# A change to a kernel

A Trainium2 kernel in raw Bass. Each change is traced through the code before it is run; then its result is given, and at the end why.

## The inputs

From the reference program:

~~~python
kernel_name = 'mk_xattn_seq_d4_seqx_r4_f4b385'
~~~

The reference program's inputs, by name, type and shape:

~~~text
x: float32 [8, 112, 256]
ctx_768: float32 [8, 375, 192]
mask_BxS_bf0: bool [8, 112]
mask_BxS2_bf0: bool [8, 375]
L0_xattn_Wq1: float32 [256, 1024]
L0_xattn_Wk1: float32 [256, 1024]
L0_xattn_Wv1: float32 [256, 1024]
L0_xattn_Wo1: float32 [1024, 256]
L0_xattn_bo1: float32 [256]
L0_xattn_Wq2: float32 [256, 1024]
L0_xattn_Wk2: float32 [192, 1024]
L0_xattn_Wv2: float32 [192, 1024]
L0_xattn_Wo2: float32 [1024, 256]
L0_xattn_bo2: float32 [256]
L0_xattn_Wp: float32 [256, 2048]
L0_xattn_bp: float32 [2048]
L0_xattn_Wf: float32 [1024, 256]
L0_xattn_bf: float32 [256]
L0_xattn_g1: float32 [256]
L0_xattn_b1: float32 [256]
L0_xattn_g2: float32 [256]
L0_xattn_b2: float32 [256]
L0_xattn_g3: float32 [256]
L0_xattn_b3: float32 [256]
L1_xattn_wq1: float32 [256, 1024]
L1_xattn_wk1: float32 [256, 1024]
L1_xattn_wv1: float32 [256, 1024]
L1_xattn_wo1: float32 [1024, 256]
L1_xattn_bo1: float32 [256]
L1_xattn_wq2: float32 [256, 1024]
L1_xattn_wk2: float32 [192, 1024]
L1_xattn_wv2: float32 [192, 1024]
L1_xattn_wo2: float32 [1024, 256]
L1_xattn_bo2: float32 [256]
L1_xattn_w_ff1: float32 [256, 2048]
L1_xattn_b_ff1: float32 [2048]
L1_xattn_w_ff2: float32 [1024, 256]
L1_xattn_b_ff2: float32 [256]
L1_xattn_ln1_g: float32 [256]
L1_xattn_ln1_b: float32 [256]
L1_xattn_ln2_g: float32 [256]
L1_xattn_ln2_b: float32 [256]
L1_xattn_ln3_g: float32 [256]
L1_xattn_ln3_b: float32 [256]
L2_xattn_Wq: float32 [256, 1024]
L2_xattn_Wk: float32 [192, 1024]
L2_xattn_Wv: float32 [192, 1024]
L2_xattn_Wo: float32 [1024, 256]
L2_xattn_bo: float32 [256]
L2_xattn_gamma: float32 [256]
L2_xattn_beta: float32 [256]
L3_xattn_ln1_w: float32 [256]
L3_xattn_ln1_b: float32 [256]
L3_xattn_qkv_w: float32 [256, 768]
L3_xattn_qkv_b: float32 [768]
L3_xattn_proj_w: float32 [256, 256]
L3_xattn_proj_b: float32 [256]
L3_xattn_ln2_w: float32 [256]
L3_xattn_ln2_b: float32 [256]
L3_xattn_q_w: float32 [256, 256]
L3_xattn_q_b: float32 [256]
L3_xattn_k_w: float32 [192, 256]
L3_xattn_k_b: float32 [256]
L3_xattn_v_w: float32 [192, 256]
L3_xattn_v_b: float32 [256]
L3_xattn_out_w: float32 [256, 256]
L3_xattn_out_b: float32 [256]
L3_xattn_ln3_w: float32 [256]
L3_xattn_ln3_b: float32 [256]
L3_xattn_mlp1_w: float32 [256, 1024]
L3_xattn_mlp1_b: float32 [1024]
L3_xattn_mlp2_w: float32 [1024, 256]
L3_xattn_mlp2_b: float32 [256]
~~~

## The kernel

This version passes the check below. Parts that the changes do not touch are left out, as marked.

~~~python
from collections import namedtuple
from contextlib import ExitStack
import numpy as np
import concourse.bass as bass
from concourse import mybir
B, T, C = 8, 112, 256
S2, E = 375, 192
SP = S2 + 1
KM = S2 // 3
H = 16
PAIR = 2 * T
NPAIR = B // 2
CHUNK = 4 * T
EPS = 1e-5
MASKED = -1e38
LAG_T, LAG_A = 2, 3
FOLLOW_STEP = .4
WO_AFTER, LNH_AFTER, LNT_AFTER = 1.1, 2.5, 3.1
NP_, WQ = 4, 512
Stage = namedtuple("Stage", "i self_ small ln res q k v o items loop_items end_items qscale escale nscale")
def make_stages():
    W = 1024
    L0s = dict(i=0, self_=True, small=False, ln=0, res=0, q=(0, 0, W), k=(1, 0, W), v=(2, 0, W), o=(3, 0, C),
               loop_items=((5, 4), (6, 5)), end_items=((4, 0), (7, 1)), qscale=0.125, escale=1.0, nscale=1.0)
    L0c = dict(i=1, self_=False, small=False, ln=1, res=1, q=(0, 0, W), k=(4, 0, W), v=(5, 0, W), o=(1, 0, C),
               loop_items=((8, 2), (9, 3)), end_items=((10, 0),), qscale=0.125, escale=1.0, nscale=1.0)
    L1s = dict(i=2, self_=True, small=False, ln=3, res=3, q=(4, 0, W), k=(5, 0, W), v=(1, 0, W), o=(2, 0, C),
               loop_items=((16, 0), (17, 3)), end_items=((15, 4), (18, 5)), qscale=0.125, escale=1.0, nscale=1.0)
    L1c = dict(i=3, self_=False, small=False, ln=4, res=4, q=(4, 0, W), k=(0, 0, W), v=(3, 0, W), o=(5, 0, C),
               loop_items=((19, 1), (20, 2)), end_items=((21, 4),), qscale=0.125, escale=1.0, nscale=1.0)
    L2c = dict(i=4, self_=False, small=False, ln=6, res=6, q=(0, 0, W), k=(3, 0, W), v=(5, 0, W), o=(1, 0, C),
               loop_items=((26, 2), (27, 4)), end_items=(), qscale=1.0, escale=1.0, nscale=0.125)
    L3s = dict(i=5, self_=True, small=True, ln=7, res=7, q=(2, 0, W), k=(2, 512, W), v=(4, 0, 512), o=(4, 1024, C),
               loop_items=((29, 3), (28, 0)), end_items=(), qscale=1.0, escale=0.25, nscale=1.0)
    L3c = dict(i=6, self_=False, small=True, ln=8, res=8, q=(0, 0, 512), k=(3, 0, 512), v=(3, 1024, 512),
               o=(0, 1024, C), loop_items=((30, 5), (31, 1)), end_items=(), qscale=1.0, escale=0.25, nscale=1.0)
    return [Stage(items=None, **s) for s in (L0s, L0c, L1s, L1c, L2c, L3s, L3c)]
FF = namedtuple("FF", "value gate out ln res bias act early late")
FFS = {
    1: FF(2, 3, 0, 2, 2, 0, "erf", ((11, 4), (12, 5), (13, 1)), (14, 2)),
    3: FF(1, 2, 4, 5, 5, 16, "tanh", ((22, 0), (23, 3), (24, 5)), (25, 1)),
    6: FF(None, 5, 1, 9, 9, 32, "erf", (), None),
}
FIRST_ITEMS = ((0, 0), (1, 1), (2, 2), (3, 3))
FIRST_CHUNKS = 12
N_LN = 10
Ev = namedtuple("Ev", "kind st a b par batch n seg prev", defaults=(None,) * 7)
def affine(c0, c1=0):
    return (c0, c1)
def at(c, p, plus=0):
    return c[0] + plus + c[1] * p if c[1] else c[0] + plus
DONE_KINDS = {"q": "q_lo", "k": "k_lo", "v": "v_ready", "wo": "x_ready", "ff2": "x_ready", "lnt": "hT_ready",
              "ffg": "gelu_ready", "ffa": "hid_ready"}
class Shape:
    def __init__(self, st):
        self.G = 4 if st.self_ else 1
        self.NU = H // self.G
        self.HPT = 4 if st.small else 2
        self.NT = H // self.HPT
        self.M = 32 if st.small else 64
        self.keys = T if st.self_ else S2
        self.KT = 1 if st.self_ else 3
        self.krows = T if st.self_ else KM
        self.VH = H * self.M // 512
        self.NV = self.VH * self.KT
        self.NO = 1 if st.small else 2
def build_schedule():
    stages = make_stages()
    shapes = [Shape(s) for s in stages]
    base = {"u": [0], "k": [0], "q": [0], "v": [0], "a": [0], "m": [0]}
    for s, sh in zip(stages, shapes):
        base["u"].append(base["u"][-1] + B * sh.NU)
        base["k"].append(base["k"][-1] + sh.NT * (NPAIR if s.self_ else B))
        base["q"].append(base["q"][-1] + sh.NT * NPAIR)
        base["v"].append(base["v"][-1] + sh.NV * B)
        base["a"].append(base["a"][-1] + sh.NO * B)
        base["m"].append(base["m"][-1] + (B if s.small else 0))
    def kv_pieces(st, tb, tp, with_k, with_q):
        sh = shapes[st.i]
        qs = [Ev("q", st, a=t, batch=tp) for t in range(sh.NT)] if with_q else []
        ks = [Ev("k", st, a=t, batch=tp if st.self_ else tb) for t in range(sh.NT)] if with_k else []
        vs = [Ev("v", st, a=hf, b=m, batch=tb) for hf in range(sh.VH) for m in range(sh.KT)]
        return qs, ks, vs
    def pair_events(st, last):
        sh = shapes[st.i]
        out = []
        def put(time, kind, **kw):
            out.append((time, Ev(kind, st, **kw)))
        for par in range(2):
            t0 = par * sh.NU
            me, nxt, nxt_pair = affine(par, 2), affine(par + 1, 2), affine(1, 1)
            for u in range(sh.NU):
                put(t0 + u, "scores", a=u, par=par, batch=me)
                put(t0 + u + 1, "norm", a=u, par=par, batch=me)
                put(t0 + u + LAG_T + .4, "trans", a=u, par=par, batch=me)
                put(t0 + u + LAG_A + .8, "av", a=u, par=par, batch=me)
                per = sh.NU // sh.NO
                if u % per == per - 1:
                    put(t0 + u + LAG_A + .85, "ao", a=u // per, par=par, batch=me)
            end = t0 + sh.NU - 1 + LAG_A
            put(end + 1 + WO_AFTER, "wo", a=st.res, b=st.res < N_LN - 1, par=par, batch=me)
            put(end + 1 + LNH_AFTER, "lnh", a=st.res + 1, par=par, batch=me)
            put(end + 1 + LNT_AFTER, "lnt", a=st.res + 1, par=par, batch=me)
            if st.i == 0:
                put(t0 + 1.5, "ctx", par=par, batch=me)
            if not (last and par == 1):
                put(t0 + (LAG_A - 2 if st.self_ else LAG_A + 3), "src", par=par, batch=nxt)
                if st.small:
                    put(t0 + sh.NU / 2, "mask", par=par + 1, batch=nxt)
                if st.self_:
                    for hf in range(sh.VH):
                        put(t0 + LAG_A + .2 + .4 * hf, "v", a=hf, b=0, par=par, batch=nxt)
                else:
                    for t in range(sh.NT):
                        ready = (t + 1) * sh.HPT - 1 + .2
                        at_ = max(ready, LAG_A + 4.2 + t) if sh.NT == 8 else ready
                        put(t0 + at_, "k", a=t, par=par, batch=nxt)
                    for m in range(sh.KT):
                        if st.small:
                            put(t0 + 8.6 + 2 * m, "v", a=0, b=m, par=par, batch=nxt)
                        else:
                            put(t0 + LAG_A + 9.6 + 1.5 * m, "v", a=0, b=m, par=par, batch=nxt)
                            put(end + .9 + m, "v", a=1, b=m, par=par, batch=nxt)
            if par == 1 and not last:
                for t in range(sh.NT):
                    if not st.self_:
                        put(t0 + (t + 1) * sh.HPT - 1 + .6, "q", a=t, par=par, batch=nxt_pair)
                    else:
                        step = 1 if st.small else .75
                        put(t0 + .2 + step * t, "q", a=t, par=par, batch=nxt_pair)
                        put(t0 + .55 + step * t, "k", a=t, par=par, batch=nxt_pair)
        for n, (i, slot) in enumerate(st.loop_items):
            put(sh.NU / 4 + n * sh.NU / 2, "w", a=i, b=slot, par=0, batch=affine(0, 1))
        if last:
            n = len(st.end_items) * 4
            for m, (i, slot) in enumerate((i, c) for i in st.end_items for c in range(4)):
                put(LAG_A + 1 + m * (2 * sh.NU - LAG_A - 2) / n, "w", a=i[0], b=i[1], par=0, batch=affine(slot))
        return out
    segments = []
    def prologue(st):
        qs, ks, vs = kv_pieces(st, affine(0), affine(0), True, True)
        zero = [Ev("zero", st, batch=affine(0))] if st.small and st.self_ else []
        mask = [Ev("mask", st, par=0, batch=affine(0))] if st.small else []
        return zero + mask + [e for pair in zip(qs, ks) for e in pair] + vs
    def in_turn(events, t0=0.0, step=1.0):
        return [(t0 + step * i, e) for i, e in enumerate(events)]
    segs = []
    def load(st, item, slot):
        return [Ev("w", st, a=item, b=slot, batch=affine(c)) for c in range(4)]
    def norm_of(st, group, b):
        return [Ev(kind, st, a=group, par=b % 2, batch=affine(b)) for kind in ("lnh", "lnt")]
    s0 = stages[0]
    qs, ks, vs = kv_pieces(s0, affine(0), affine(0), True, True)
    w_first = [load(s0, i, slot) for i, slot in FIRST_ITEMS]
    ln_first = [Ev("ln0", s0, a=0, par=b, batch=affine(b)) for b in range(2)] + norm_of(s0, 0, 0) + norm_of(s0, 0, 1)
    first = ln_first[:2] + w_first[0][:1] + ln_first[2:4] + w_first[0][1:2] + ln_first[4:] + w_first[0][2:] + w_first[1] + w_first[2]
    first.append(Ev("src", s0, batch=affine(0)))
    first += prologue(s0)
    segs.append((0, 1, in_turn(first)))
    ln_rest = []
    for b in range(2, B):
        t = .25 + (b - 2) * 1.2
        ln_rest.append((t, Ev("ln0", s0, a=0, par=b % 2, batch=affine(b))))
        ln_rest += [(t + .5, norm_of(s0, 0, b)[0]), (t + 1.0, norm_of(s0, 0, b)[1])]
    ln_rest += [(1.2 + c, e) for c, e in enumerate(w_first[3])]
    for st in stages:
        L = 2 * shapes[st.i].NU
        normal = pair_events(st, False)
        now = [(t, e) for t, e in normal if t < L]
        left = [(t - L, e._replace(par=e.par - 2, batch=(e.batch[0] - e.batch[1], e.batch[1]))) for t, e in normal if t >= L]
        segs.append((0, 1, now + (ln_rest if st.i == 0 else [])))
        segs.append((1, 3, now + left))
        final = pair_events(st, True) + left
        after = stages[st.i + 1] if st.i + 1 < len(stages) else None
        follow = prologue(after) if after else []
        qk = [e for e in follow if e.kind in ("q", "k", "zero", "mask")]
        v_first = [e for e in follow if e.kind == "v"]
        src_first = Ev("src", after, batch=affine(0)) if after else None
        bias_next = Ev("bo", st, a=st.res + 2, par=0, batch=affine(0)) if st.res + 2 < N_LN else None
        drain = L + LAG_A + .85
        if bias_next:
            final.append((drain + 5, bias_next))
        if st.i not in FFS:
            final += [(L - .5, src_first)]
            final += in_turn(qk, L + .2, FOLLOW_STEP) + in_turn(v_first, max(drain, L + .2 + FOLLOW_STEP * (len(qk) - 2)), .4)
            segs.append((3, 4, final))
            continue
        ff = FFS[st.i]
        glu = ff.value is not None
        def first_product(c, t0, step):
            out = []
            for t in range(8):
                out.append((t0 + t * step, Ev("ffg", st, a=t, b=c)))
                if glu:
                    out.append((t0 + (t + .5) * step, Ev("ffa", st, a=t, b=c)))
            return out
        def norms(c, t0, step):
            out = []
            if ff.res < N_LN - 1:
                for j in range(4):
                    lnh, lnt = norm_of(st, ff.res + 1, 4 * c + j)
                    out += [(t0 + step * j, lnh), (t0 + step * j + .6 * step, lnt)]
            return out
        final += first_product(0, drain + .02, .8)
        segs.append((3, 4, final))
        ev = []
        for n, (i, slot) in enumerate(ff.early):
            ev += [(n * 3.0 + .6 * c, e) for c, e in enumerate(load(st, i, slot))]
        for c in range(2):
            t0 = 8.0 * c
            ev += [(t0 + .1 + j, Ev("ff2", st, a=ff.res, b=j, par=j % 2, batch=affine(4 * c + j))) for j in range(4)]
            if c == 0:
                ev += first_product(1, t0 + 3.6, .5)
        ev += norms(0, 1.9, 1.0)
        if ff.res + 2 < N_LN:
            ev.append((12.5, Ev("bo", st, a=ff.res + 2, par=0, batch=affine(0))))
        if ff.late:
            ev += [(12.6 + .1 * c, e) for c, e in enumerate(load(st, *ff.late))]
        ev += norms(1, 9.9, 1.0)
        if after:
            ev.append((8.3 if after.self_ else 0.0, src_first))
            ev += in_turn(qk, 12.2, .2) + in_turn(v_first, 12.3 + .2 * len(qk), .2)
        segs.append((3, 4, ev))
    def made_by(e):
        sh = shapes[e.st.i]
        b0, b1 = e.batch or (0, 0)
        if e.kind in ("q", "k"):
            n = affine(base[e.kind][e.st.i] + sh.NT * b0 + e.a + 1, sh.NT * b1)
        elif e.kind == "v":
            n = affine(base["v"][e.st.i] + sh.NV * b0 + e.a * sh.KT + e.b + 1, sh.NV * b1)
        elif e.kind in ("wo", "ff2", "lnt"):
            n = affine(8 * e.a + b0 + 1, b1)
        else:
            n = affine(16 * sorted(FFS).index(e.st.i) + 8 * e.b + e.a + 1)
        return DONE_KINDS[e.kind], n
    n0 = w0 = 0
    item_done = {}
    made = dict.fromkeys(DONE_KINDS.values(), 0)
    held = [None, None]
    for p0, p1, timed in segs:
        events = [e for _, e in sorted(timed, key=lambda x: x[0])]
        times = [t for t, _ in sorted(timed, key=lambda x: x[0])]
        looped = p1 - p0 > 1
        n = sum(e.kind in DONE_KINDS for e in events)
        w = sum(e.kind == "w" for e in events)
        made_here = {k: sum(DONE_KINDS.get(e.kind) == k for e in events) for k in made}
        assert not looped or (n % 2 == 0 and w % 2 == 0)
        ns, ws = (n, w) if looped else (0, 0)
        before = {k: affine(made[k] - made_here[k] * p0 * looped, made_here[k] * looped) for k in made}
        own = [e for e in events if e.kind in DONE_KINDS][-2:] if looped else []
        turn_before = [None, None]
        for k, e in enumerate(own):
            kind, c = made_by(e)
            turn_before[(n0 + k) % 2] = kind, affine(c[0] - c[1], c[1])
        exact = not looped or all(a == b[0] and at(b[1], p0) == a_n for (a, a_n), b in zip(held, turn_before))
        in_bank = [None, None]
        at_n = at_w = 0
        out = []
        for e, time in zip(events, times):
            num = prev = None
            if e.kind in DONE_KINDS:
                num = affine(n0 + at_n - ns * p0, ns)
                bank = num[0] % 2
                if in_bank[bank]:
                    prev = (made_by(in_bank[bank]),)
                elif exact:
                    prev = (turn_before[bank],) if looped else held[bank] and ((held[bank][0], affine(held[bank][1])),)
                elif at_n == 0:
                    prev = tuple(before.items())
                in_bank[bank] = e
                at_n += 1
            free = affine(n0 + at_n - ns * p0, ns)
            if e.kind == "w":
                num = affine(w0 + at_w - ws * p0, ws)
                at_w += 1
                item_done[e.a] = max(item_done.get(e.a, 0), w0 + at_w + ws * (p1 - 1 - p0))
            out.append((time, e._replace(n=num, seg=free, prev=prev)))
        segments.append((p0, p1, out))
        for bank in range(2):
            if in_bank[bank]:
# ... lines 281 to 287 left out
ITEM_OF = {
    0: dict(q=0, k=1, v=2, o=3), 1: dict(q=4, k=5, v=6, o=7), 2: dict(q=11, k=12, v=13, o=14),
    3: dict(q=15, k=16, v=17, o=18), 4: dict(q=22, k=23, v=24, o=25), 5: dict(q=26, k=26, v=27, o=27),
    6: dict(q=28, k=29, v=29, o=28),
}
FF_ITEMS = {1: (8, 9, 10), 3: (19, 20, 21), 6: (None, 30, 31)}
def program(nc, x_in, ctxT, wts, lnp, bo, bff, bsm, mask_s, mask_x, out):
    F32, F32R, I32, U8 = mybir.dt.float32, mybir.dt.float32r, mybir.dt.int32, mybir.dt.uint8
    ACT, ALU, AX = mybir.ActivationFunctionType, mybir.AluOpType, mybir.AxisListType
    stages, shapes, base, segments, item_done = build_schedule()
    with ExitStack() as ctx:
        def sb(name, shape, dt=F32):
            return ctx.enter_context(nc.sbuf_tensor(name, shape, dt))
        def sem(name):
            return ctx.enter_context(nc.semaphore(name))
        x = sb("x", [T, B, C])
        hT_hi, hT_lo = sb("hT_hi", [128, 2, B * T], F32R), sb("hT_lo", [128, 2, B * T], F32R)
        W = sb("W", [128, 6, 2, 2048], F32R)
        wraw = sb("wraw", [128, 2, WQ])
        KS = sb("KS", [128, H, SP], F32R)
        V = sb("V", [128, 3, 1024])
        QH, QL = sb("QH", [128, H, PAIR], F32R), sb("QL", [128, H, PAIR], F32R)
        AOT_hi, AOT_lo = sb("AOT_hi", [128, 8, T], F32R), sb("AOT_lo", [128, 8, T], F32R)
        P = sb("P", [128, NP_, CHUNK])
        PT = sb("PT", [128, 2, CHUNK])
# ... lines 313 to 327 left out
        ctx_split = nc.dram_tensor("ctx_split", [B, 128, 3 * SP], F32).ap()
        def bank(name):
            return ctx.enter_context(nc.psum_tensor(name, [128, 512], F32))
# ... lines 331 to 334 left out
        def raw(e):
            n = e.n[0]
            if n < FIRST_CHUNKS and e.n[1] == 0:
                return n % 4, (wraw[:, n % 4, :] if n % 4 < 2 else
                               P[:, :, :].rearrange("p a n -> p (a n)")[:, (n % 4 - 2) * WQ:(n % 4 - 1) * WQ])
            return n % 2, wraw[:, n % 2, :]
        def raw_count(e):
            n, step = e.n
            if n < FIRST_CHUNKS and step == 0:
                return affine(16 * (n // 4 + 1))
            return affine(16 * ((n - FIRST_CHUNKS) // 2 + 1 + FIRST_CHUNKS // 4), 16 * (step // 2))
# ... lines 346 to 382 left out
        block = ctx.enter_context(nc.Block())
        def unit(e, p, u=None):
            sh = shapes[e.st.i]
            u = e.a if u is None else u
            return at(affine(base["u"][e.st.i] + e.par * sh.NU + u, 2 * sh.NU), p)
        def unit_ring(e, u=None):
            return (e.a if u is None else u) % 4
        def of_batch(e, p, per):
            return at(affine(per * e.batch[0], per * e.batch[1]), p)
        def k_tiles_before(e, p):
            sh = shapes[e.st.i]
            step = sh.NT if e.st.self_ else 2 * sh.NT
            off = 0 if e.st.self_ else e.par * sh.NT
            return at(affine(base["k"][e.st.i] + off, step), p)
        def wait(eng, s, n):
            if type(n) is int and n <= 0:
                return
            eng.wait_ge(s, n)
        def wait_apart(eng, s, n):
            if type(n) is not int:
                n = eng.to_reg(n)
            elif n <= 0:
                return
            eng.wait_ge(const_ready, 1)
            eng.wait_ge(s, n)
        def side(e):
            return e.par % 2
        def v_column(e, parity):
            return 512 * parity if e.st.small and not e.st.self_ else 0
        def bank_of(e):
            return e.n[0] % 2
        def walk(eng, emit, delays={}):
            for p0, p1, timed in segments:
                events = [e for _, e in sorted(timed, key=lambda x: x[0] + delays.get(x[1].kind, 0))]
                if p1 - p0 > 1:
                    with eng.Fori(p0, p1) as p:
                        for e in events:
                            emit(e, p)
                else:
                    for e in events:
                        emit(e, p0)
        def w_view(slot, hl, col, n):
            return W[:, slot, hl, col:col + n]
        def hidden(buf):
            return buf[:, :, :].rearrange("p h n -> p (h n)")[:, 0:8 * CHUNK].rearrange("p (t n) -> p t n", t=8)
        def k_rewritable(e, p):
            st = e.st
            sh = shapes[st.i]
            if e.batch[1] == 0:
                return base["u"][st.i]
            last_unit = (e.a * sh.HPT + sh.HPT - 1) // sh.G
            if e.kind == "q" or st.self_:
                return at(affine(base["u"][st.i] + (2 * e.batch[0] - 1) * sh.NU + last_unit + 1, 2 * sh.NU), p)
            return at(affine(base["u"][st.i] + (e.batch[0] - 1) * sh.NU + last_unit + 1, 2 * sh.NU), p)
        def ff_before(st):
            done = [FFS[i].res for i in FFS if i < st.i]
            return 8 * (max(done) + 1) if done else 0
        def gelu_buf(i):
            return P[:, :, :].rearrange("p a n -> p (a n)")[:, i * CHUNK:(i + 1) * CHUNK]
        @block.sync
        def _(sp):
            sp.dma_start(lnp_sb[:, :, :, :], lnp).then_inc(consts_in, 16)
            sp.dma_start(bff_sb[:, :], bff).then_inc(consts_in, 16)
            sp.dma_start(bsm_sb[:, :, :], bsm).then_inc(consts_in, 16)
            sp.dma_start(x[:, :, :], x_in).then_inc(x_in_sem, 16)
            for i in range(2):
                sp.dma_start(bo_b[:, i, :], bo[i:i + 1, :].broadcast_to([T, C])).then_inc(bo_in, 16)
            def emit(e, p):
                st = e.st
                if e.kind == "w":
                    buf, view = raw(e)
                    wait_apart(sp, w_lo, at(e.n, p, -3 if e.n[0] < FIRST_CHUNKS and not e.n[1] else -1))
                    col = at(affine(e.batch[0] * WQ, e.batch[1] * WQ), p)
                    sp.dma_start(view, wts[e.a, :, bass.ds(col, WQ)]).then_inc(wraw_in[buf], 16)
                elif e.kind == "src":
                    wait_apart(sp, v_ready, base["v"][st.i] + of_batch(e, p, shapes[st.i].NV))
                    sh = shapes[st.i]
                    if st.self_:
                        wait_apart(sp, hT_ready, 8 * st.ln + of_batch(e, p, 1) + 1)
                        sv = src[:, 0:4 * T].bitcast(F32).rearrange("p (a k t) -> p a k t", a=2, k=2)
                        tok = of_batch(e, p, T)
                        sp.dma_start(sv[:, 0, :, :], hT_hi[:, :, bass.ds(tok, T)].bitcast(F32)).then_inc(src_in, 16)
                        sp.dma_start(sv[:, 1, :, :], hT_lo[:, :, bass.ds(tok, T)].bitcast(F32)).then_inc(src_in, 16)
                    else:
                        wait_apart(sp, k_lo, base["k"][st.i] + of_batch(e, p, sh.NT))
                        sp.wait_ge(ctx_out, 16 * (B - 1) if st.i == 1 and e.batch == affine(0) else 16 * B)
                        n = 3 * SP // 2
                        for h in range(2):
                            sp.dma_start(src[:, h * n:(h + 1) * n].bitcast(F32),
                                         ctx_split[bass.ds(of_batch(e, p, 1), 1), :, h * n:(h + 1) * n]
                                         .rearrange("a p n -> (a p) n")).then_inc(src_in, 16)
                elif e.kind == "mask":
                    words = shapes[st.i].keys // 4 if st.self_ else SP // 4
                    wait_apart(sp, maxed, base["u"][st.i] if e.batch[1] == 0 else unit(e, p, -shapes[st.i].NU))
                    msrc = mask_s if st.self_ else mask_x
                    sp.dma_start(mask_words[:, side(e), 0:words],
                                 msrc[bass.ds(of_batch(e, p, 1), 1), :].broadcast_to([T, words])).then_inc(mask_in[side(e)], 16)
                elif e.kind == "ctx":
                    b = of_batch(e, p, 1)
                    wait_apart(sp, ctx_lo, b)
                    wait_apart(sp, ctx_lo2, b)
                    sp.dma_start(craw[:, :, :], ctxT[:, bass.ds(b, 1), :, :].rearrange("p b k t -> p (b k) t")).then_inc(craw_in, 16)
                    wait_apart(sp, ctx_lo, b + 1)
                    wait_apart(sp, ctx_lo2, b + 1)
                    sp.dma_start(ctx_split[bass.ds(b, 1), :, :].rearrange("a p n -> (a p) n"),
                                 cst[:, :, :].rearrange("p a n -> p (a n)")).then_inc(ctx_out, 16)
                if e.kind == "ff2" and st.i == 6:
                    sp.wait_ge(x_ready, 8 * e.a + e.batch[0] + 1)
                    b = e.batch[0]
                    sp.dma_start(out[:, b, :], x[:, b, :]).then_inc(out_done, 16)
                if e.kind == "bo":
                    sp.wait_ge(x_ready, 8 * (e.a - 1))
                    sp.dma_start(bo_b[:, e.a % 2, :], bo[e.a:e.a + 1, :].broadcast_to([T, C])).then_inc(bo_in, 16)
            walk(sp, emit)
            sp.wait_ge(out_done, 16 * B)
        @block.tensor
        def _(pe):
            def mm(o, l, r, first, last):
                return nc.tensor.matmul(o, l, r, start=first, stop=last)
            def accumulate(o, passes):
                for i, (l, r) in enumerate(passes):
                    ins = mm(o, l, r, i == 0, i == len(passes) - 1)
                return ins
            done = {"q_lo": q_lo, "k_lo": k_lo, "v_ready": v_ready, "x_ready": x_ready, "hT_ready": hT_ready,
                    "gelu_ready": gelu_ready, "hid_ready": hid_ready}
            def piece_start(e, p):
                for name, n in e.prev or ():
                    if n != affine(0):
                        wait(pe, done[name], at(n, p))
            seen = set()
            def weights_ready(item):
                if item not in seen:
                    seen.add(item)
                    pe.wait_ge(w_lo, item_done[item])
            pe.wait_ge(const_ready, 1)
            def emit(e, p):
                st = e.st
                sh = shapes[st.i]
                if e.kind in ("q", "k") and (e.kind == "q" or st.self_):
                    role = st.q if e.kind == "q" else st.k
                    weights_ready(ITEM_OF[st.i][e.kind])
                    tok = of_batch(e, p, PAIR)
                    wait(pe, hT_ready, 8 * st.ln + of_batch(e, p, 2) + 2)
                    piece_start(e, p)
                    slot, col, ks = role
                    passes = []
                    for k in range(2):
                        hi = w_view(slot, 0, col + k * ks + e.a * 128, 128)
                        lo = w_view(slot, 1, col + k * ks + e.a * 128, 128)
                        ah, al = hT_hi[:, k, bass.ds(tok, PAIR)], hT_lo[:, k, bass.ds(tok, PAIR)]
                        passes += [(hi, ah), (hi, al), (lo, ah)]
                    accumulate(pG[bank_of(e)][:, 0:PAIR], passes).then_inc(pieces, 1)
                elif e.kind == "k":
                    weights_ready(ITEM_OF[st.i]["k"])
                    pe.wait_ge(src_in, 32 * 8 * st.i + of_batch(e, p, 32) + 32)
                    piece_start(e, p)
                    slot, col, ks = st.k
                    wv = [[w_view(slot, hl, col + k * ks + e.a * 128, 128) for hl in range(2)] for k in range(2)]
                    s = [src[:, i * SP:(i + 1) * SP] for i in range(3)]
                    accumulate(pG[bank_of(e)][:, 0:SP],
                               [(wv[0][0], s[0]), (wv[0][0], s[1]), (wv[0][1], s[0]), (wv[1][0], s[2]), (wv[1][1], s[2])]
                               ).then_inc(pieces, 1)
                elif e.kind == "v":
                    weights_ready(ITEM_OF[st.i]["v"])
                    pe.wait_ge(src_in, 32 * 8 * st.i + of_batch(e, p, 32) + 32)
                    piece_start(e, p)
                    slot, col, ks = st.v
                    wv = [[w_view(slot, hl, col + k * ks + e.a * 512, 512) for hl in range(2)] for k in range(2)]
                    if st.self_:
                        a = [[src[:, (hl * 2 + k) * T:(hl * 2 + k + 1) * T] for hl in range(2)] for k in range(2)]
# ... lines 553 to 559 left out
                elif e.kind == "scores":
                    U = unit(e, p)
# ... lines 562 to 579 left out
                elif e.kind == "trans":
                    U = unit(e, p)
# ... lines 582 to 587 left out
                elif e.kind == "av":
                    U = unit(e, p)
# ... lines 590 to 592 left out
                    if e.a % per == 0:
                        A = at(affine(base["a"][st.i] + e.par * sh.NO + o, 2 * sh.NO), p)
# ... lines 595 to 597 left out
                    for g in range(sh.G):
# ... lines 599 to 603 left out
                        for m in range(sh.KT):
                            vs = side(e) if st.self_ else m
                            pt = PT[0:sh.krows, e.a % 2, (g + m) * T:(g + m + 1) * T]
                            passes.append((V[0:sh.krows, vs, vc + h * sh.M:vc + (h + 1) * sh.M], pt))
                        ins = accumulate(ob[row:row + sh.M, t * T:(t + 1) * T], passes)
                    ins.then_inc(attended, 1)
                elif e.kind == "wo":
                    weights_ready(ITEM_OF[st.i]["o"])
                    pe.wait_ge(ao_lo, at(affine(base["a"][st.i] + (e.par + 1) * sh.NO, 2 * sh.NO), p))
                    piece_start(e, p)
                    slot, col, ks = st.o
                    passes = []
                    for t in range(sh.NT):
                        hi, lo = w_view(slot, 0, col + t * C, C), w_view(slot, 1, col + t * C, C)
                        passes += [(AOT_hi[:, t, :], hi), (AOT_hi[:, t, :], lo), (AOT_lo[:, t, :], hi)]
                    accumulate(pG[bank_of(e)][0:T, 0:C], passes).then_inc(pieces, 1)
# ... lines 620 to 626 left out
                elif e.kind in ("ffg", "ffa"):
                    ff = FFS[st.i]
                    slot = ff.gate if e.kind == "ffg" else ff.value
                    weights_ready(FF_ITEMS[st.i][1 if e.kind == "ffg" else 0])
                    pe.wait_ge(hT_ready, 8 * ff.ln + 4 * (e.b + 1))
                    piece_start(e, p)
                    passes = []
                    for k in range(2):
                        hi, lo = w_view(slot, 0, k * 1024 + e.a * 128, 128), w_view(slot, 1, k * 1024 + e.a * 128, 128)
                        ah, al = hT_hi[:, k, e.b * CHUNK:(e.b + 1) * CHUNK], hT_lo[:, k, e.b * CHUNK:(e.b + 1) * CHUNK]
                        passes += [(hi, ah), (hi, al), (lo, ah)]
                    accumulate(pG[bank_of(e)][:, 0:CHUNK], passes).then_inc(pieces, 1)
                elif e.kind == "ff2":
                    ff = FFS[st.i]
                    weights_ready(FF_ITEMS[st.i][2])
                    k = sorted(FFS).index(st.i)
# ... lines 643 to 646 left out
                    for t in range(8):
                        a = slice(e.b * T, (e.b + 1) * T)
                        hi, lo = w_view(ff.out, 0, t * C, C), w_view(ff.out, 1, t * C, C)
                        passes += [(gh[:, t, a], hi), (gh[:, t, a], lo), (gl[:, t, a], hi)]
                    accumulate(pG[bank_of(e)][0:T, 0:C], passes).then_inc(pieces, 1)
            walk(pe, emit)
        @block.scalar
        def _(act):
            act.wait_ge(consts_in, 48)
            def emit(e, p):
                st = e.st
                sh = shapes[st.i]
                g = pG[bank_of(e)] if e.n is not None and e.kind != "w" else None
                if e.kind == "q":
                    act.wait_ge(pieces, at(e.n, p, 1))
# ... lines 662 to 664 left out
                    if st.small:
                        act.wait_ge(q_zero, 3)
                        for i in range(4):
                            r = slice(32 * i, 32 * i + 32)
                            ins = act.activation(QH[r, 4 * e.a + i, :], g[r, 0:PAIR], ACT.Identity,
                                                 bias=bsm_sb[r, 0 if st.self_ else 3, e.a:e.a + 1])
                        ins.then_inc(q_hi, 1)
                    else:
                        act.activation(QH[0:64, 2 * e.a, :], g[0:64, 0:PAIR], ACT.Copy, scale=st.qscale)
                        act.activation(QH[64:128, 2 * e.a + 1, :], g[64:128, 0:PAIR], ACT.Copy, scale=st.qscale).then_inc(q_hi, 1)
                        act.activation(QH[0:64, 2 * e.a + 1, :], g[64:128, 0:PAIR], ACT.Copy, scale=st.qscale).then_inc(q_dup, 1)
                elif e.kind == "k":
                    n = PAIR if st.self_ else SP
# ... lines 678 to 681 left out
                    if st.small:
                        act.activation(KS[:, e.a, 0:n], g[:, 0:n], ACT.Identity,
                                       bias=bsm_sb[:, 1 if st.self_ else 4, e.a:e.a + 1]).then_inc(k_hi, 1)
                    else:
                        act.activation(KS[0:64, 2 * e.a, 0:n], g[0:64, 0:n], ACT.Copy)
                        act.activation(KS[64:128, 2 * e.a + 1, 0:n], g[64:128, 0:n], ACT.Copy).then_inc(k_hi, 1)
                elif e.kind == "v":
# ... lines 689 to 694 left out
                    else:
# ... lines 696 to 698 left out
                        wait(act, attended, at(c, p))
                    slot = (e.batch[0] % 2) if st.self_ else e.b
                    col = e.a * 512 + v_column(e, e.batch[0] % 2)
                    act.activation(V[0:sh.krows, slot, col:col + 512], g[0:sh.krows, :], ACT.Copy).then_inc(v_ready, 1)
                elif e.kind == "scores":
                    U = unit(e, p)
# ... lines 705 to 709 left out
                    for i in range(sh.G):
                        n = sh.keys
                        o = P[0:T, unit_ring(e), i * n:(i + 1) * n]
                        s = o if st.small else pS[e.a % 2][0:T, i * n:(i + 1) * n]
                        ins = act.activation(o, s, ACT.Exp, bias=nmax[:, unit_ring(e), i:i + 1], scale=st.escale,
                                             accum_out=rsum[:, unit_ring(e), i:i + 1])
                    ins.then_inc(exped, 1)
                elif e.kind == "trans":
                    U = unit(e, p)
# ... lines 719 to 722 left out
                elif e.kind == "ao":
                    per = sh.NU // sh.NO
                    act.wait_ge(attended, unit(e, p, (e.a + 1) * per - 1) + 1)
                    wait(act, x_ready, 8 * st.res + of_batch(e, p, 1))
                    ob = pO[e.a if sh.NO == 2 else side(e)]
                    if st.small:
                        for t in range(4):
                            ins = act.activation(AOT_hi[:, t, :], ob[:, t * T:(t + 1) * T], ACT.Identity,
                                                 bias=bsm_sb[:, 2 if st.self_ else 5, t:t + 1])
                    else:
                        ins = act.activation(AOT_hi[:, 4 * e.a:4 * e.a + 4, :],
                                             ob[:, 0:4 * T].rearrange("p (t n) -> p t n", t=4), ACT.Copy)
                    ins.then_inc(ao_hi, 1)
                elif e.kind == "lnt":
                    act.wait_ge(pieces, at(e.n, p, 1))
                    for k in range(2):
                        ins = act.activation(hT_hi[:, k, bass.ds(of_batch(e, p, T), T)], g[:, k * T:(k + 1) * T], ACT.Identity,
                                             bias=lnp_sb[:, e.a, 1, k:k + 1], scale=lnp_sb[:, e.a, 0, k:k + 1])
                    ins.then_inc(hT_hi_ready, 1)
                elif e.kind == "ffg":
                    ff = FFS[st.i]
                    N = 16 * sorted(FFS).index(st.i) + 8 * e.b + e.a
                    act.wait_ge(pieces, at(e.n, p, 1))
                    col = ff.bias + e.a + (8 if ff.value is not None else 0)
                    if ff.value is not None:
                        wait(act, hid_ready, N - 1 if N % 16 > 1 else N - N % 16)
                        o = gelu_buf(N % 2)
                        if N % 16 < 2:
                            act.wait_ge(transposed, base["u"][st.i + 1])
                    else:
                        wait(act, hid_lo, N - 1)
                        o = PT[:, N % 2, :]
                        if N % 16 < 2:
                            act.wait_ge(attended, base["u"][st.i + 1])
                    fn = ACT.Gelu if ff.act == "erf" else ACT.Gelu_apprx_tanh
                    act.activation(o, g[:, 0:CHUNK], fn, bias=bff_sb[:, col:col + 1]).then_inc(gelu_ready, 1)
            walk(act, emit, dict(scores=.65, trans=.1, q=.15, k=.15, v=.15, ao=.2, lnt=.2, ffg=.15))
        @block.vector
        def _(dve):
            dve.wait_ge(consts_in, 48)
            dve.wait_ge(const_ready, 1)
            def split_w(e, p):
                buf, view = raw(e)
                dve.wait_ge(wraw_in[buf], at(raw_count(e), p))
                wait(dve, pieces, at(e.seg, p))
                col = at(affine(e.batch[0] * WQ, e.batch[1] * WQ), p)
                dve.tensor_copy(W[:, e.b, 0, bass.ds(col, WQ)], view).then_inc(w_hi, 1)
                if e.n[0] < FIRST_CHUNKS and not e.n[1]:
                    dve.wait_ge(w_hi, e.n[0] + 1)
                    dve.tensor_tensor(W[:, e.b, 1, bass.ds(col, WQ)], view, W[:, e.b, 0, bass.ds(col, WQ)].bitcast(F32),
                                      ALU.subtract).then_inc(w_lo, 1)
            def layer_norm(e, p, group):
                n = 8 * group + of_batch(e, p, 1)
                xb = x[:, bass.ds(of_batch(e, p, 1), 1), :].rearrange("p a n -> p (a n)")
                wait_apart(dve, ln_mv, n)
                if group:
                    wait_apart(dve, x_ready, n - 7)
                dve.bn_stats(bn6[:, :], xb).then_inc(ln_stats, 1)
                wait_apart(dve, ln_stats, n + 1)
                dve.bn_aggr(mv[:, side(e), :], bn6[:, :]).then_inc(ln_mv, 1)
            def residual(e, p, ps):
                r = 8 * e.a + of_batch(e, p, 1)
                xb = x[:, bass.ds(of_batch(e, p, 1), 1), :].rearrange("p a n -> p (a n)")
                dve.wait_ge(bo_in, 16 * (e.a + 1) if e.a else 32)
                wait(dve, x_ready, r)
                dve.tensor_tensor(tmp[0:T, :], ps, bo_b[:, e.a % 2, :], ALU.add).then_inc(res_tmp, 1)
                dve.wait_ge(res_tmp, r + 1)
                dve.tensor_tensor(xb, xb, tmp[0:T, :], ALU.add).then_inc(x_ready, 1)
            def emit(e, p):
                st = e.st
                sh = shapes[st.i]
                isp = e.n is not None and e.kind != "w"
                g = pG[bank_of(e)] if isp else None
                if e.kind == "w":
                    split_w(e, p)
# ... lines 798 to 804 left out
                elif e.kind == "q":
                    Q = at(affine(base["q"][st.i] + sh.NT * e.batch[0] + e.a, sh.NT * e.batch[1]), p)
# ... lines 807 to 814 left out
                    else:
                        D = at(affine(base["q"][st.i] + sh.NT * e.batch[0] + e.a, sh.NT * e.batch[1]), p)
                        dve.wait_ge(q_dup, D + 1)
                        if st.i == 0 and e.batch[1] == 0:
                            dve.wait_ge(q_zero, 1)
                        dve.scalar_tensor_tensor(QL[0:64, 2 * e.a, :], g[0:64, 0:PAIR], st.qscale,
                                                 QH[0:64, 2 * e.a, :].bitcast(F32), ALU.mult, ALU.subtract)
                        dve.scalar_tensor_tensor(QL[64:128, 2 * e.a + 1, :], g[64:128, 0:PAIR], st.qscale,
                                                 QH[64:128, 2 * e.a + 1, :].bitcast(F32), ALU.mult, ALU.subtract)
                        dve.tensor_copy(QH[64:128, 2 * e.a, :], QH[0:64, 2 * e.a, :].bitcast(F32)).then_inc(q_lo, 1)
                elif e.kind == "k":
                    n = PAIR if st.self_ else SP
                    K = at(affine(base["k"][st.i] + sh.NT * e.batch[0] + e.a, sh.NT * e.batch[1]), p)
# ... lines 828 to 835 left out
                elif e.kind == "scores":
                    U = unit(e, p)
# ... lines 838 to 844 left out
                    else:
# ... lines 846 to 860 left out
                        dve.wait_ge(rawmaxed, i + 1)
                        dve.tensor_scalar(nmax[:, r, 0:sh.G], rawmax[:, 0:sh.G], -st.escale, None, ALU.mult).then_inc(maxed, 1)
                elif e.kind == "norm":
                    U = unit(e, p)
# ... lines 865 to 867 left out
                elif e.kind == "ao":
                    A = at(affine(base["a"][st.i] + e.par * sh.NO + e.a, 2 * sh.NO), p)
# ... lines 870 to 906 left out
                elif e.kind in ("ffg", "ffa"):
                    ff = FFS[st.i]
                    if e.kind == "ffg" and ff.value is not None:
                        return
                    k = sorted(FFS).index(st.i)
                    N = 16 * k + 8 * e.b + e.a
                    dve.wait_ge(gelu_ready, N + 1)
                    if ff.value is not None:
                        dve.wait_ge(pieces, at(e.n, p, 1))
                        if e.b == 0 and e.a == 0:
                            dve.wait_ge(attended, base["u"][st.i + 1])
                        col = ff.bias + e.a
                        dve.scalar_tensor_tensor(PT[:, N % 2, :], g[:, 0:CHUNK], bff_sb[:, col:col + 1], gelu_buf(N % 2),
                                                 ALU.add, ALU.mult).then_inc(hid_ready, 1)
# ... lines 921 to 923 left out
                    if e.b == 1 and e.a == 0:
                        dve.wait_ge(x_ready, 8 * ff.res + 4)
                    hid = PT[:, N % 2, :]
                    dve.tensor_copy(hidden(KS)[:, e.a, :], hid).then_inc(hid_hi, 1)
                    dve.wait_ge(hid_hi, N + 1)
                    dve.tensor_tensor(hidden(QH)[:, e.a, :], hid, hidden(KS)[:, e.a, :].bitcast(F32), ALU.subtract).then_inc(hid_lo, 1)
            walk(dve, emit, dict(scores=.3, norm=.35, q=.3, k=.3, ao=.3, wo=.2, lnt=.3, w=.3, ffg=.3, ffa=.3, ff2=.2))
        @block.gpsimd
        def _(pool):
# ... lines 933 to 942 left out
            def rstd_of(e, p, group):
                n = 8 * group + of_batch(e, p, 1)
                wait_apart(pool, ln_mv, n + 1)
                pool.tensor_scalar(ve[:, side(e):side(e) + 1], mv[:, side(e), 1:2], EPS, None, ALU.add).then_inc(ln_ve, 1)
                pool.wait_ge(ln_ve, n + 1)
                pool.tensor_tensor(rstd[:, side(e):side(e) + 1], ve[:, side(e):side(e) + 1], mhalf[:, :], ALU.pow).then_inc(ln_rstd, 1)
            def emit(e, p):
# ... lines 950 to 962 left out
                elif e.kind == "norm":
                    U = unit(e, p)
                    r = unit_ring(e)
                    wait_apart(pool, recip, U + 1)
                    for i in range(sh.G):
                        n = sh.keys
                        o = P[0:T, r, i * n:(i + 1) * n]
                        ins = pool.tensor_scalar(o, o, rinv[:, r, i:i + 1], st.nscale, ALU.mult, ALU.mult)
                    ins.then_inc(normed, 1)
                elif e.kind == "ln0":
# ... lines 973 to 984 left out
                elif e.kind == "mask":
# ... lines 986 to 994 left out
                    else:
                        pool.tensor_scalar(mf, mf, 1.0, 1.0, ALU.mult, ALU.mult).then_inc(mask_ready, 1)
            walk(pool, emit, dict(norm=.4, wo=.5, ff2=.5, w=.3))
def pack_weights(g):
    def k256(w):
        return w.reshape(2, 128, 1024).transpose(1, 0, 2).reshape(128, 2048)
    def k192(w):
        return np.concatenate([w[:128], np.concatenate([w[128:], w[128:]], 0)], 1)
    def o1024(w):
        return w.reshape(8, 128, 256).transpose(1, 0, 2).reshape(128, 2048)
    def pad_heads(w):
        k = w.shape[0]
        return np.concatenate([w.reshape(k, 16, 16), np.zeros((k, 16, 16), w.dtype)], 2).reshape(k, 512)
    def pad_rows(w):
        return np.concatenate([w.reshape(16, 16, 256), np.zeros((16, 16, 256), w.dtype)], 1).reshape(4, 128, 256) \
            .transpose(1, 0, 2).reshape(128, 1024)
    def tiles(w):
        return w.reshape(2, 128, w.shape[1]).transpose(1, 0, 2).reshape(128, 2 * w.shape[1])
    L0, L1, L2, L3 = ("L%d_xattn_" % i for i in range(4))
    qkv = g[L3 + "qkv_w"]
    items = [k256(g[L0 + "Wq1"]), k256(g[L0 + "Wk1"]), k256(g[L0 + "Wv1"]), o1024(g[L0 + "Wo1"]),
             k256(g[L0 + "Wq2"]), k192(g[L0 + "Wk2"]), k192(g[L0 + "Wv2"]), o1024(g[L0 + "Wo2"]),
             k256(g[L0 + "Wp"][:, :1024]), k256(g[L0 + "Wp"][:, 1024:]), o1024(g[L0 + "Wf"]),
# ... lines 1018 to 1025 left out
             k256(g[L3 + "mlp1_w"]), o1024(g[L3 + "mlp2_w"])]
    return np.stack(items)
def kernel(**inputs):
    import concourse.bacc as bacc
    from concourse.bass_utils import run_bass_kernel_spmd
    g = {k: np.asarray(v) for k, v in inputs.items()}
    L0, L1, L2, L3 = ("L%d_xattn_" % i for i in range(4))
    def cols(v):
        return v.reshape(-1, 128).T
    def small(v):
        return cols(np.concatenate([v.reshape(16, 16), np.zeros((16, 16), v.dtype)], 1).reshape(512))
    def words(m):
        m = np.ascontiguousarray(m).view(np.uint8)
        return np.concatenate([m, np.zeros((B, -m.shape[1] % 4), np.uint8)], 1).view(np.int32)
# ... lines 1040 to 1054 left out
    }
    arrays = {k: np.ascontiguousarray(v) for k, v in arrays.items()}
    nc = bacc.Bacc("TRN2", target_bir_lowering=False, num_devices=1, dynamic_dma_scratch_size=1024)
    aps = [nc.dram_tensor(k, v.shape, mybir.dt.from_np(v.dtype), kind="ExternalInput").ap() for k, v in arrays.items()]
    out = nc.dram_tensor("out", (T, B, C), mybir.dt.float32, kind="ExternalOutput").ap()
# ... lines 1060 to 1063 left out
~~~

## The check

Each version is built for the chip and then run in the instruction-level simulator with its race detector on. The run must end, and the outputs must be finite and agree with the reference within bounds. A version can fail by a data race, a semaphore race, a deadlock, NaN or inf, wrong values, a read of memory that it has not written, or a refusal by the build. The simulator fills memory that was never written with NaN and refuses most reads of bytes that still belong to an earlier tile.

## Change 1, to the kernel above

~~~diff
--- before.py
+++ after.py
@@ -17,15 +17,15 @@
 FOLLOW_STEP = .4
 WO_AFTER, LNH_AFTER, LNT_AFTER = 1.1, 2.5, 3.1
 NP_, WQ = 4, 512
-Stage = namedtuple("Stage", "i self_ small ln res q k v o items loop_items end_items qscale escale nscale")
+Stage = namedtuple("Stage", "i self_ small ln res q k v o head_items loop_items end_items qscale escale nscale")
 def make_stages():
     W = 1024
     L0s = dict(i=0, self_=True, small=False, ln=0, res=0, q=(0, 0, W), k=(1, 0, W), v=(2, 0, W), o=(3, 0, C),
-               loop_items=((5, 4), (6, 5)), end_items=((4, 0), (7, 1)), qscale=0.125, escale=1.0, nscale=1.0)
+               loop_items=((5, 4), (6, 5)), end_items=((4, 0),), qscale=0.125, escale=1.0, nscale=1.0)
     L0c = dict(i=1, self_=False, small=False, ln=1, res=1, q=(0, 0, W), k=(4, 0, W), v=(5, 0, W), o=(1, 0, C),
                loop_items=((8, 2), (9, 3)), end_items=((10, 0),), qscale=0.125, escale=1.0, nscale=1.0)
     L1s = dict(i=2, self_=True, small=False, ln=3, res=3, q=(4, 0, W), k=(5, 0, W), v=(1, 0, W), o=(2, 0, C),
-               loop_items=((16, 0), (17, 3)), end_items=((15, 4), (18, 5)), qscale=0.125, escale=1.0, nscale=1.0)
+               loop_items=((16, 0), (17, 3)), end_items=((15, 4),), qscale=0.125, escale=1.0, nscale=1.0)
     L1c = dict(i=3, self_=False, small=False, ln=4, res=4, q=(4, 0, W), k=(0, 0, W), v=(3, 0, W), o=(5, 0, C),
                loop_items=((19, 1), (20, 2)), end_items=((21, 4),), qscale=0.125, escale=1.0, nscale=1.0)
     L2c = dict(i=4, self_=False, small=False, ln=6, res=6, q=(0, 0, W), k=(3, 0, W), v=(5, 0, W), o=(1, 0, C),
@@ -34,12 +34,13 @@
                loop_items=((29, 3), (28, 0)), end_items=(), qscale=1.0, escale=0.25, nscale=1.0)
     L3c = dict(i=6, self_=False, small=True, ln=8, res=8, q=(0, 0, 512), k=(3, 0, 512), v=(3, 1024, 512),
                o=(0, 1024, C), loop_items=((30, 5), (31, 1)), end_items=(), qscale=1.0, escale=0.25, nscale=1.0)
-    return [Stage(items=None, **s) for s in (L0s, L0c, L1s, L1c, L2c, L3s, L3c)]
-FF = namedtuple("FF", "value gate out ln res bias act early late")
+    head = {1: ((7, 1),), 2: ((14, 2),), 3: ((18, 5),), 4: ((25, 1),)}
+    return [Stage(head_items=head.get(s["i"], ()), **s) for s in (L0s, L0c, L1s, L1c, L2c, L3s, L3c)]
+FF = namedtuple("FF", "value gate out ln res bias act early")
 FFS = {
-    1: FF(2, 3, 0, 2, 2, 0, "erf", ((11, 4), (12, 5), (13, 1)), (14, 2)),
-    3: FF(1, 2, 4, 5, 5, 16, "tanh", ((22, 0), (23, 3), (24, 5)), (25, 1)),
-    6: FF(None, 5, 1, 9, 9, 32, "erf", (), None),
+    1: FF(2, 3, 0, 2, 2, 0, "erf", ((11, 4), (12, 5), (13, 1))),
+    3: FF(1, 2, 4, 5, 5, 16, "tanh", ((22, 0), (23, 3), (24, 5))),
+    6: FF(None, 5, 1, 9, 9, 32, "erf", ()),
 }
 FIRST_ITEMS = ((0, 0), (1, 1), (2, 2), (3, 3))
 FIRST_CHUNKS = 12
@@ -168,7 +169,8 @@
         normal = pair_events(st, False)
         now = [(t, e) for t, e in normal if t < L]
         left = [(t - L, e._replace(par=e.par - 2, batch=(e.batch[0] - e.batch[1], e.batch[1]))) for t, e in normal if t >= L]
-        segs.append((0, 1, now + (ln_rest if st.i == 0 else [])))
+        head = [(1.2 + c * (L - 2.5) / 4, e) for item, slot in st.head_items for c, e in enumerate(load(st, item, slot))]
+        segs.append((0, 1, now + head + (ln_rest if st.i == 0 else [])))
         segs.append((1, 3, now + left))
         final = pair_events(st, True) + left
         after = stages[st.i + 1] if st.i + 1 < len(stages) else None
@@ -214,8 +216,6 @@
         ev += norms(0, 1.9, 1.0)
         if ff.res + 2 < N_LN:
             ev.append((12.5, Ev("bo", st, a=ff.res + 2, par=0, batch=affine(0))))
-        if ff.late:
-            ev += [(12.6 + .1 * c, e) for c, e in enumerate(load(st, *ff.late))]
         ev += norms(1, 9.9, 1.0)
         if after:
             ev.append((8.3 if after.self_ else 0.0, src_first))
@@ -493,7 +493,7 @@
                 if e.kind == "bo":
                     sp.wait_ge(x_ready, 8 * (e.a - 1))
                     sp.dma_start(bo_b[:, e.a % 2, :], bo[e.a:e.a + 1, :].broadcast_to([T, C])).then_inc(bo_in, 16)
-            walk(sp, emit)
+            walk(sp, emit, dict(w=-1.0))
             sp.wait_ge(out_done, 16 * B)
         @block.tensor
         def _(pe):
~~~

### Trace

1. The diff in its order.
 - `Stage`: field `items` becomes `head_items`.
 - L0s `end_items` loses (7, 1), and L1s loses (18, 5).
 - A new `head` table: stage 1 loads item 7 into slot 1, stage 2 item 14 into slot 2, stage 3 item 18 into slot 5, stage 4 item 25 into slot 1.
 - `FF` loses `late`, and so do its three rows.
 - The `(0, 1, ...)` segment gains `head` at `1.2 + c * (L - 2.5) / 4`, touching `W`, `wraw`, `wraw_in`, `w_hi`, `w_lo`.
 - The `ff.late` block goes.
 - The sync walk gets `dict(w=-1.0)`.

2. Names and fields. `Stage(head_items=head.get(s["i"], ()), **s)` supplies every field, since the dicts hold the other fourteen. `FF` has eight fields and each row gives eight values. `ff.late` is read nowhere else in print. `load` is a local of `build_schedule` defined before the stage loop. Its batch is `affine(c)`, so the column is `c * WQ`, a plain integer. Construction goes through on the printed lines.

3. Are the target slots free when the head loads write them?
 - Slot 1 in stage 1 held item 1, the k weights of stage 0. Their last k piece belongs to stage 0, and the stage 1 prologue reads slots 0, 4 and 5.
 - Slot 2 in stage 2 held item 8, the value of FF 1, finished in the segment before.
 - Slot 5 in stage 3 held item 12, the k weights of stage 2.
 - Slot 1 in stage 4 held item 19, the value of FF 3.

 `split_w` has `wait(dve, pieces, at(e.seg, p))`, which holds each overwrite until every piece scheduled before it has completed. No reader of the old contents comes later, so the overwrite is ordered.

4. Numbering of chunks. Chunks before stage 1: 12 in the first segment; 4 for item 3; 2 loop items over 4 trips, which is 8; 4 for item 4. So w0 = 28. A looped segment keeps w = 2, even, so the assertion holds. Chunk 28 uses buffer 0 with `raw_count` 16 * ((28 - 12)//2 + 1 + 3) = 192. Buffer 0 received 3 first chunks (0, 4, 8), then 12, 14, ..., 28, which is 9 more: 12 DMAs, 192. The counts agree.

5. The sync walk with w one unit early. The w order among themselves is unchanged. Each DMA after the first 12 chunks waits for `w_lo` at n - 1, meaning chunk n - 2 has been split. Could that chunk depend on a `src` DMA that now stands behind? In stage 0's end, loads come at 4, 4.75, 5.5 and 6.25. The one at 5.5 is issued at 4.5 and waits for the split of time 4.0, which needs only pieces before 4.0, whose `src` came earlier. In the FF segment the spacing is .6, so chunk n - 2 lies 1.2 back, more than the 1.0 shift. In the first segment a tie with the preceding event sorts stably behind it. These spots raise no cycle.

6. When is a head item needed? Item 7 is `ITEM_OF[1]["o"]`, first requested at `wo` by `weights_ready(ITEM_OF[st.i]["o"])`, which is `pe.wait_ge(w_lo, item_done[item])`. Stage 1 is cross attention: G = 1, NU = 16 // 1 = 16, L = 32. For par 0, t0 = 0 and `end = t0 + sh.NU - 1 + LAG_A` = 0 + 16 - 1 + 3 = 18. `put(end + 1 + WO_AFTER, "wo", ...)` gives 18 + 1 + 1.1 = 20.1. Since 20.1 < 32 the event is in `now`, in segment (0, 1), the same segment as the head loads.

7. Times of the head loads in stage 1. The step is (32 - 2.5)/4 = 7.375, so the chunks stand at 1.2, 8.575, 15.95 and 23.325. The loop items (8 at 4, 9 at 12) interleave. The w order is 7c0 = chunk 28, 8c0 = 29, 7c1 = 30, 9c0 = 31, 7c2 = 32, 7c3 = 33. `item_done[7]` is the maximum `w0 + at_w` = 28 + 6 = 34. The PE wait at time 20.1 is therefore `w_lo >= 34`, and it includes the chunk of time 23.325.

8. Can the chunk of time 23.325 complete while the PE stands at time 20.1? Its `seg` is `free = n0 + at_n`, counting every event in `DONE_KINDS` sorted before it. `"wo"` is in `DONE_KINDS` and 20.1 < 23.325, so that wo is counted. `split_w` runs `wait(dve, pieces, at(e.seg, p))` before `tensor_copy(W[...]).then_inc(w_hi, 1)`. If the wo piece has zero-based number n, the wait asks for at least n + 1. On the PE, `pieces` reaches n + 1 only from that wo's `accumulate(...).then_inc(pieces, 1)`, which stands behind the wait of step 7 on the same stream.

9. Could `w_lo` reach 34 by another road? Chunk 33 is not one of the first 12, so its low half is not written by the printed DVE branch; the gpsimd branch is in left-out lines of `emit`. Splits 28 to 32 bring `w_lo` to 33 at most. The low half subtracts the high half, which the DVE has not yet written for chunk 33, and a 34th increment before the 34th split would have to break that data flow. The sync shift only brings the raw DMA forward to 22.325; the raw bytes may arrive, but the block is the DVE's wait on `pieces`. The cycle is PE wo → `w_lo` 34 → DVE split of chunk 33 → `pieces` n + 1 → PE wo. Every schedule meets it.

10. Do other stages behave the same? Stage 2 is self attention: NU = 4, L = 8, `end` = 6, wo at 8.1 ≥ 8, so it moves to the next segment. Its head chunks stand at 1.2, 2.575, 3.95 and 5.325, all complete earlier, so item 14 closes well. Stages 3 and 4 have NU = 16 and repeat the 20.1 against 23.325 collision with items 18 and 25, though stage 1 stops first. In the earlier version items 7 and 18 were loaded as end items and item 25 late in the FF segment, each before its stage's first trip, so the wo wait was met on arrival.

11. Weighing. Slots, names, buffer counts and sync order hold up. The head spread was evidently sized so that it ends inside one pair, but in a cross stage the first wo falls in that same pair. The forecast is a hang in stage 1, first trip, at the wo of batch 0, with the tensor engine waiting on `w_lo` and the vector engine on `pieces`. No earlier race or wrong value was found.

Verdict before the run: it deadlocks (chance of passing: 3 in 100).

### Result

The version deadlocked.

~~~text
DeadlockException: Deadlock detected!
simulate(): machine quiescent with 6 timeline(s) still parked — deadlock:
  Core 0: DVE waits for PE, PE waits for PL, PL waits for DVE.
  The program has branches, so an instruction said to be still to come may never run.
  Core 0: DVE is stuck at I-23351 (EventSemaphore, just before kernel.py:788): pieces (Sem120) is 141 and must be >= 142. PE I-3109 (Matmult, kernel.py:501) would add 1, but comes 24 instructions after I-3085, where PE is stuck; 622 more instructions would add to it.
  Core 0: PE is stuck at I-3085 (EventSemaphore, just before kernel.py:501): w_lo (Sem116) is 33 and must be >= 34. PL I-30474 (TensorTensor, kernel.py:961) would add 1, but comes 11 instructions after I-30457, where PL is stuck; 82 more instructions would add to it.
  Core 0: PL is stuck at I-30457 (TensorScalarPtr, kernel.py:970): recip (Sem126) is 51 and must be >= 52. DVE I-23364 (Reciprocal, kernel.py:867) would add 1, but comes 8 instructions after I-23351, where DVE is stuck; 412 more instructions would add to it.
  Core 0: ACT is stuck at I-16647 (EventSemaphore, just before kernel.py:722): transposed (Sem128) is 50 and must be >= 51. PE I-3114 (Matmult, kernel.py:586) would add 1, but comes 28 instructions after I-3085, where PE is stuck; 413 more instructions would add to it.
  Core 0: SP is stuck at I-321 (EventSemaphore, just before kernel.py:471): v_ready (Sem139) is 27 and must be >= 28. ACT I-16654 (Activation, kernel.py:702) would add 1, but comes 5 instructions after I-16647, where ACT is stuck; 132 more instructions would add to it.
~~~

## Trying a fix

Steps 6 to 9 found this fault, and step 10 its repeats: PE is stuck with `w_lo` 33 of 34, DVE with `pieces` 141 of 142. The `head` spread must put all four chunks before a cross stage's first `wo`, at 20.1; changing the step mends stages 1, 3 and 4.

~~~diff
--- before.py
+++ after.py
@@ -170,5 +170,5 @@
         now = [(t, e) for t, e in normal if t < L]
         left = [(t - L, e._replace(par=e.par - 2, batch=(e.batch[0] - e.batch[1], e.batch[1]))) for t, e in normal if t >= L]
-        head = [(1.2 + c * (L - 2.5) / 4, e) for item, slot in st.head_items for c, e in enumerate(load(st, item, slot))]
+        head = [(1.2 + c * (L / 2 + 1.5) / 4, e) for item, slot in st.head_items for c, e in enumerate(load(st, item, slot))]
         segs.append((0, 1, now + head + (ln_rest if st.i == 0 else [])))
         segs.append((1, 3, now + left))
~~~

With L = 32 the chunks stand at 1.2, 5.575, 9.95 and 14.325, so no split counts the `wo` piece; with L = 8 the times stay as they were. Order and counts are still six chunks, and `item_done[7]` stays 34. Sync issues the last at 13.325, after its `src` of time 6. The remaining risk is a fault in a later stage that this deadlock hid, or in left-out waits; the printed order speaks for a pass. Chance of passing: 88 in 100.

The patched version passed the check.

The run confirms that the new step removes the ring and that nothing the deadlock hid fails the check; the patched version was not run on a chip. It cures the fault and gives up only the spread across the whole pair: the last chunk stands at 14.325. "Order and counts are still six chunks" is half false: the count stays, but item 7's third chunk now precedes item 9's. Returning items 7 and 18 to `end_items` would not be enough with the old step, since item 25 would still meet the first `wo` of stage 4. It too would have to be loaded before its stage, which takes back most of the move; that version was not run.

## Why change 1 failed

The rule comes from code and message: an engine's stream must not wait for work that other streams place behind a result which it gives only after that wait. Before the change, item 7 was loaded in stage 0's `end_items`, so its chunks came before every piece of stage 1. A chip would hang too: the Trainium skill's page on debugging hangs names unsatisfiable semaphore waits as a cause.

The trace in hindsight. The forecast of a hang was right. Steps 6 to 8 decided it.

Step 9 closes the ring through "DVE split of chunk 33". DVE never gets there. It stops earlier, at a wait on `pieces` just before the first addition in `residual`, likely in the left-out lines that call it for that `wo`, at 20.3 against 23.625 for the split. Pool, waiting for `recip`, is a third member: the Reciprocal for unit 51 has its DVE place at 20.35.

Step 9's "the raw bytes may arrive" also fails: SP is parked at the `src` of time 22.0 (`v_ready` >= 28 is 16 + 6 * 2, batch 2), ahead of chunk 33's DMA at 22.325. The split's own wait would also block, so the outcome stands.

Step 9 left the low-half writer to unprinted lines; the message shows it is Pool's TensorTensor. Step 10's repeats in stages 3 and 4 were not run. The patched version lacks them, since its last head chunk stands at 14.325 in every cross stage that has one.

To carry over. When a weight load is moved into the segment that also consumes it, compare the scheduled time of its last chunk with the first consumer's wait, for every stage length, and follow each in-order stream that the chunk passes through.
